# A change to a kernel

A Trainium2 kernel in Tile. Each change is traced through the code before it is run; then its result is given, and at the end why.

## The inputs

From the reference program:

~~~python
kernel_name = 'mk_gnn_resnorm_d4_gnn_r32_69cb88'
~~~

The reference program's inputs, by name, type and shape:

~~~text
x: float32 [3125, 128]
src: int32 [103125]
dst: int32 [103125]
edge_weight: float32 [103125]
L0_gnn_weight: float32 [128, 128]
L0_gnn_b: float32 [128]
L1_gnn_W: float32 [128, 128]
L1_gnn_att_src: float32 [4, 32]
L1_gnn_att_dst: float32 [4, 32]
L1_gnn_gat_bias: float32 [128]
L1_gnn_skip_W: float32 [128, 128]
L1_gnn_skip_b: float32 [128]
L1_gnn_ln_g: float32 [128]
L1_gnn_ln_b: float32 [128]
L2_gnn_Wq: float32 [128, 128]
L2_gnn_Wk: float32 [128, 128]
L2_gnn_Wv: float32 [128, 128]
L2_gnn_Wo: float32 [128, 128]
L3_gnn_w1_l: float32 [128, 256]
L3_gnn_w1_r: float32 [128, 256]
L3_gnn_b1: float32 [256]
L3_gnn_w2_l: float32 [256, 128]
L3_gnn_w2_r: float32 [256, 128]
L3_gnn_b2: float32 [128]
~~~

## The kernel

This version passes the check below. Parts that the changes do not touch are left out, as marked.

~~~python
from contextlib import ExitStack
import concourse.bass as bass
from concourse import mybir
from concourse.masks import make_identity
from concourse._compat import with_exitstack
F32 = mybir.dt.float32
BF16 = mybir.dt.bfloat16
I32 = mybir.dt.int32
AF = mybir.ActivationFunctionType
OP = mybir.AluOpType
AX = mybir.AxisListType
PSUM = bass.MemoryType.PSUM
P = 128
N = 3125
NB = 25
NP = NB * P
# ... lines 17 to 19 left out
G = 4
# ... lines 21 to 27 left out
EPS = 1e-5
# ... lines 29 to 32 left out
):
    nc = tc.nc
    cst = ctx.enter_context(tc.tile_pool(name="cst", bufs=1))
    dram = ctx.enter_context(tc.tile_pool(name="dram", bufs=1, space=bass.MemoryType.DRAM))
    table = dram.tile([NT, 2], F32, name="table")
    cd = dram.tile([NB, P, NP], F32, name="cd")
    ctd = dram.tile([NB, P, NP], F32, name="ctd")
    ident = cst.tile([P, P], F32, name="ident")
# ... lines 41 to 44 left out
    deg = cst.tile([P, NB], F32, name="deg")
# ... lines 46 to 53 left out
    def after_all(d, those):
        for e in those:
            info = mybir.DependencyInfo(mybir.DependencyClass.Sync, mybir.DependencyReason.DATA)
            tc.add_manual_dep(d.ins, e.ins.name, info, reason="additions to the table")
    with ExitStack() as st:
        ep = st.enter_context(tc.tile_pool(name="ep", bufs=1))
# ... lines 60 to 91 left out
        order = ep.tile([P, (2 * G - 1) * P], F32, name="order")
# ... lines 93 to 157 left out
    def copy(o, i):
        evac[0] ^= 1
        if evac[0]:
            nc.scalar.copy(o, i)
        else:
            nc.vector.tensor_copy(o, i)
    def transposed(ps, o, i):
        for b0, n in GB:
# ... lines 166 to 170 left out
        for b0, n in GB:
# ... lines 172 to 179 left out
        for b0, n in GB:
# ... lines 181 to 189 left out
    def layer_norm(o, i):
        with tc.tile_pool(name="ln", bufs=1) as lp:
            bs = lp.tile([P, NB, 6], F32, name="bs")
            mv = lp.tile([P, NB, 2], F32, name="mv")
# ... lines 194 to 197 left out
            sd = lp.tile([P, NB], F32, name="sd")
# ... lines 199 to 203 left out
    with ExitStack() as st:
        fp = st.enter_context(tc.tile_pool(name="fp0", bufs=1))
        cp = st.enter_context(tc.tile_pool(name="cp0", bufs=2))
# ... lines 207 to 213 left out
        for i in range(NB):
            cw = cp.tile([P, NP, 2], F32, name="cw")
# ... lines 216 to 226 left out
    with ExitStack() as st:
        lp = st.enter_context(tc.tile_pool(name="lp1", bufs=1))
        asr = lp.tile([P, H, NP], F32, name="asr")
        adc = lp.tile([P, NB, H], F32, name="adc")
        with tc.tile_pool(name="fp1", bufs=1) as fp, tc.tile_pool(name="ps1", bufs=4, space=PSUM) as ps:
# ... lines 232 to 248 left out
        cp = st.enter_context(tc.tile_pool(name="cp1", bufs=2))
        sp = st.enter_context(tc.tile_pool(name="sp1", bufs=3))
        ps = st.enter_context(tc.tile_pool(name="ps1b", bufs=4, space=PSUM))
        ap = st.enter_context(tc.tile_pool(name="ap1", bufs=2, space=PSUM))
        def counts(i):
            cc = cp.tile([P, NP], F32, name="cc")
            nc.sync.dma_start(cc, cd[i])
            own = cc[:, i * P : (i + 1) * P]
            nc.vector.tensor_tensor(own, own, ident, OP.add)
            no = cp.tile([P, NP], BF16, name="no")
            nc.gpsimd.tensor_scalar(no, cc, 0.0, -BIG, OP.is_equal, OP.mult)
            z = sp.tile([P, H], F32, name="z")
            return cc, no, z
# ... lines 262 to 317 left out
    scale = float(P) ** -0.5
    with ExitStack() as st:
        lp = st.enter_context(tc.tile_pool(name="lp2", bufs=1))
        qT = lp.tile([P, NP], F32, name="qT")
        kT = lp.tile([P, NP], F32, name="kT")
        with tc.tile_pool(name="fp2", bufs=1) as fp, tc.tile_pool(name="ps2", bufs=4, space=PSUM) as ps:
# ... lines 324 to 330 left out
        cp = st.enter_context(tc.tile_pool(name="cp2", bufs=2))
        sp = st.enter_context(tc.tile_pool(name="sp2", bufs=3))
# ... lines 333 to 335 left out
        for i in range(NB):
# ... lines 337 to 357 left out
            ct = cp.tile([P, NB, P], F32, name="ct")
            for b0, n in GB:
                tr = ps.tile([P, 512], F32, name="tr")
                for k in range(n):
                    nc.tensor.transpose(tr[:, k * P : (k + 1) * P], cc[:, (b0 + k) * P : (b0 + k + 1) * P], ident)
                copy(ct[:, b0 : b0 + n, :].rearrange("p b d -> p (b d)"), tr[:, : n * P])
            nc.sync.dma_start(ctd[:, :, i * P : (i + 1) * P].rearrange("b p d -> p b d"), ct)
            for b0, n in GB:
                tr = ps.tile([P, 512], F32, name="tr")
                for k in range(n):
                    nc.tensor.transpose(tr[:, k * P : (k + 1) * P], t[:, (b0 + k) * P : (b0 + k + 1) * P], ident)
                eT = sp.tile([P, 512], F32, name="eT")
                copy(eT[:, : n * P], tr[:, : n * P])
# ... lines 371 to 376 left out
    with ExitStack() as st:
        fp = st.enter_context(tc.tile_pool(name="fp3", bufs=1))
        cp = st.enter_context(tc.tile_pool(name="cp3", bufs=3))
# ... lines 380 to 382 left out
        nc.vector.tensor_scalar(rdeg, deg, 1.0, None, OP.max)
        nc.vector.reciprocal(rdeg, rdeg)
        rdr = fp.tile([P, NP], F32, name="rdr")
        for b0, n in GB:
            t = ps.tile([P, 512], F32, name="tr")
            for k in range(n):
                nc.tensor.transpose(t[:, k * P : (k + 1) * P], rdeg[:, b0 + k : b0 + k + 1].to_broadcast([P, P]), ident)
            copy(rdr[:, b0 * P : (b0 + n) * P], t[:, : n * P])
        def mean(o, i):
            acc = ap.tile([P, len(CH), 512], F32, name="acc")
            for b in range(NB):
                ct = cp.tile([P, NP], F32, name="ct")
                nc.sync.dma_start(ct, ctd[b])
                for k, (c, n) in enumerate(CH):
                    nc.tensor.matmul(acc[:, k, :n], i[:, b, :], ct[:, c : c + n], start=(b == 0), stop=(b == NB - 1))
            for k, (c, n) in enumerate(CH):
# ... lines 399 to 404 left out
        for f in range(2):
            for c, n in CH:
# ... lines 407 to 409 left out
                nc.scalar.activation(uT[:, f, c : c + n], t[:, :n], AF.Relu, bias=b1[:, f : f + 1])
        for b0, n in GB:
# ... lines 412 to 418 left out
            copy(nm[:, b0 : b0 + n, :].rearrange("p b d -> p (b d)"), t[:, : n * P])
        vT = fp.tile([P, NP], F32, name="vT")
        for c, n in CH:
# ... lines 422 to 424 left out
            copy(vT[:, c : c + n], t[:, :n])
        mean(aT, nm)
        nc.vector.tensor_tensor(aT, aT, vT, OP.add)
        nc.scalar.activation(aT, aT, AF.Sigmoid, bias=b2)
# ... lines 429 to 432 left out
ER = 816
EW = 256
WN = 5
NW = 640
NG = 5
BW = 16
# ... lines 439 to 444 stand in the diff
UP = 2.0**60
GM = 40.0
IG = [(0, 4), (4, 7), (11, 7), (18, 7)]
QG = [(0, 13), (13, 12)]
LN = N - (NB - 1) * P
GT = [(0, 4), (4, 4), (8, 4), (12, 4), (16, 4), (20, 2), (22, 2), (24, 1)]
# ... lines 451 to 455 left out
):
    nc = tc.nc
    cst = ctx.enter_context(tc.tile_pool(name="f_cst", bufs=1))
    dram = ctx.enter_context(tc.tile_pool(name="f_dram", bufs=1, space=bass.MemoryType.DRAM))
    td = dram.tile([P * ER // 16, 48], F32, name="td")
    ctd = dram.tile([NB, P, NP], BF16, name="f_ctd")
    wd = dram.tile([NP, NP], F32, name="wd")
    ident = cst.tile([P, P], F32, name="f_ident")
    make_identity(nc, ident)
    ident_b = cst.tile([P, P], BF16, name="ident_b")
    nc.vector.tensor_copy(ident_b, ident)
# ... lines 467 to 469 left out
    deg = cst.tile([P, NB], F32, name="f_deg")
    good = cst.tile([P, 4], F32, name="good")
    rr = [0]
    def copy(o, i):
        rr[0] ^= 1
        if rr[0]:
            nc.scalar.copy(o, i)
        else:
            nc.vector.tensor_copy(o, i)
    def load(name, ap, shape):
        t = cst.tile(shape, F32, name=name)
        with tc.issue_after(x_load.ins):
# ... lines 482 to 487 left out
    def split3(pool, o, i, shape, name, room=None):
        nc.scalar.copy(o(0), i)
        t = pool.tile(room or shape, F32, name=name + "1")[:, 0 : shape[1]]
        nc.vector.tensor_tensor(t, i, o(0), OP.subtract)
        nc.scalar.copy(o(1), t)
        u = pool.tile(room or shape, F32, name=name + "2")[:, 0 : shape[1]]
        nc.vector.tensor_tensor(u, t, o(1), OP.subtract)
        nc.scalar.copy(o(2), u)
    xw = cst.tile([P, NB, P], F32, name="f_xw")
    lp0 = ctx.enter_context(tc.tile_pool(name="f_lp0", bufs=2))
    zero = ctx.enter_context(ExitStack())
    zps = zero.enter_context(tc.tile_pool(name="f_zps", bufs=1, space=PSUM))
    front = ctx.enter_context(ExitStack())
    kp = front.enter_context(tc.tile_pool(name="kp", bufs=2))
    op_ = front.enter_context(tc.tile_pool(name="f_oh", bufs=2))
    of_ = front.enter_context(tc.tile_pool(name="f_of", bufs=6))
    ep = front.enter_context(tc.tile_pool(name="f_ep", bufs=1))
    cps = front.enter_context(tc.tile_pool(name="f_cps", bufs=3, space=PSUM))
    ramp = ep.tile([P, P], BF16, name="ramp")
    thr = ep.tile([P, NG], F32, name="thr")
    row_i = ep.tile([P, NG], I32, name="row_i")
    RR = ER // 16
    with ExitStack() as st:
        ea = st.enter_context(tc.tile_pool(name="f_ea", bufs=1))
        src_i = ea.tile([P, ER], I32, name="f_src_i")
        dst_i = ea.tile([P, ER], I32, name="f_dst_i")
# ... lines 514 to 516 left out
        for t, v, pad, eng in ((dst_i, dst, 8000, nc.sync), (src_i, src, 0, nc.scalar), (w_f, ew, 0, nc.sync)):
            nc.vector.memset(t[96:P, :], pad)
            body = v[0 : full * ER].rearrange("(p k) -> p k", k=ER)
            eng.dma_start(t[0:96, :], body[0:96, :])
            eng.dma_start(t[96:full, :], body[96:full, :])
            eng.dma_start(t[full : full + 1, 0:rest], v[full * ER : E].rearrange("(p k) -> p k", p=1))
        thr_i = ea.tile([P, NG], I32, name="thr_i")
        nc.gpsimd.iota(thr_i, pattern=[[P * KW, NG]], base=0, channel_multiplier=KW)
        thw_i = ea.tile([P, NW], I32, name="thw_i")
        nc.gpsimd.iota(thw_i, pattern=[[KW, NW]], base=0, channel_multiplier=0)
        base_i = ea.tile([P, 1], I32, name="base_i")
        nc.gpsimd.iota(base_i, pattern=[[0, 1]], base=0, channel_multiplier=RR)
        ramp_i = ea.tile([P, P], I32, name="f_ramp_i")
        nc.gpsimd.iota(ramp_i, pattern=[[1, P]], base=0, channel_multiplier=0)
        nc.vector.tensor_copy(thr, thr_i)
# ... lines 532 to 536 left out
        nc.vector.tensor_copy(diff[:, 0:1], ident[:, 0:1])
        nc.vector.tensor_tensor(diff[:, 1:], ident[:, 1:], ident[:, 0 : P - 1], OP.subtract)
        c_r = ea.tile([P, RR], I32, name="c_r")
        nc.vector.tensor_scalar(c_r, src_i.rearrange("p (a k) -> p a k", k=16)[:, :, 0], 7, None, OP.arith_shift_right)
        nc.vector.scalar_tensor_tensor(
            rk[:, 0:RR], dst_i.rearrange("p (a k) -> p a k", k=16)[:, :, 0], float(NB), c_r, OP.mult, OP.add
# ... lines 543 to 547 left out
        c_i = ea.tile([P, ER], I32, name="c_i")
        def rows(i):
            return i.rearrange("p (a k) -> p a k", k=16)
        dk = zps.tile([P, RR + 1], F32, name="dk", tag="acc0")
        nc.tensor.matmul(dk, diff, rk, start=True, stop=True)
        drk = ea.tile([P, RR + 1], F32, name="drk")
        nc.scalar.copy(drk, dk)
# ... lines 555 to 557 left out
        nc.vector.tensor_scalar(c_i, src_i, 7, None, OP.arith_shift_right)
        nc.vector.scalar_tensor_tensor(tab[:, :, 0, :], rows(dst_i), float(NB), rows(c_i), OP.mult, OP.add)
        nc.vector.scalar_tensor_tensor(tab[:, :, 1, :], rows(c_i), -float(P), rows(src_i), OP.mult, OP.add)
        nc.scalar.copy(tab[:, :, 2, :], rows(w_f))
        tdv = td.rearrange("(p a) k -> p (a k)", p=P)
        for h, eng in ((0, nc.sync), (64, nc.scalar)):
            eng.dma_start(tdv[h : h + 64, :], tab[h : h + 64].rearrange("p a t k -> p (a t k)"))
        less = ea.tile([P, NG, RR], F32, name="less")
        nc.vector.tensor_tensor(less, wr[:, :, 0:RR], thr[:, :, None].to_broadcast([P, NG, RR]), OP.is_lt)
        cnt = ea.tile([P, NG], F32, name="cnt")
        nc.vector.tensor_reduce(cnt, less, AX.X, OP.add)
        nc.vector.tensor_tensor(cnt, cnt, wr[:, :, RR], OP.add)
        nc.vector.tensor_scalar(cnt, cnt, 1.0, 0.0, OP.subtract, OP.max)
        nc.vector.tensor_scalar(row_i, cnt, float((P * ER - EW) // 16), None, OP.min)
        nc.vector.tensor_copy(ramp, ramp_i)
    egs = []
    for g in range(NG):
        eg = ep.tile([P, EW // 16, 3, 16], F32, name="eg", bufs=3)
        got = nc.gpsimd.indirect_dma_start(
            out=eg.rearrange("p a t k -> p (a t k)"), out_offset=None, in_=td,
            in_offset=bass.IndirectOffsetOnAxis(ap=row_i[:, g : g + 1], axis=0),
        )
        egs.append(eg)
        if g == 1:
            with tc.issue_after(got.ins):
                nc.gpsimd.memset(x[:, 0:1, 0:1], 0.0)
# ... lines 584 to 638 stand in the diff
    nc.gpsimd.memset(l0_br, 0.0)
    nc.scalar.dma_start(l0_br[0:1, :], l0_b.rearrange("(o k) -> o k", o=1))
    l1_wt = load("f_l1_wt", l1_w, [P, P])
    l1_swt = load("f_l1_swt", l1_sw, [P, P])
    gb_row = row("f_gb_row", l1_gb, P)
    sb_row = row("f_sb_row", l1_sb, P)
    g_row = row("f_g_row", l1_g, P)
# ... lines 646 to 648 left out
    for s, a in enumerate((l1_as, l1_ad)):
        for h in range(H):
            with tc.issue_after(x_load.ins):
# ... lines 652 to 655 left out
    wot = load("f_wo", l2_wo, [P, P])
    w1l = load("f_w1l", l3_w1l, [P, 2 * P])
    w1r = load("f_w1r", l3_w1r, [P, 2 * P])
    b1 = column("f_b1", l3_b1, 2 * P)
    w2l = load("f_w2l", l3_w2l.rearrange("(f p) d -> p f d", p=P), [P, 2, P])
    w2r = load("f_w2r", l3_w2r.rearrange("(f p) d -> p f d", p=P), [P, 2, P])
    b2 = row("f_b2", l3_b2, P)
# ... lines 663 to 668 stand in the diff
        for name, w in (("l1", l1_wt), ("q", wqt), ("k", wkt), ("v", wvt)):
            t = zps.tile([P, P], F32, name="trw", tag="acc3")
            nc.tensor.transpose(t, w, ident)
            tw[name] = ep.tile([P, P], F32, name="tw_" + name)
            nc.scalar.copy(tw[name], t)
        t = zps.tile([P, P], F32, name="trw", tag="acc3")
        nc.tensor.matmul(t[:, 0 : 2 * H], tw["l1"], att, start=True, stop=True)
        nc.scalar.copy(watt, t[:, 0 : 2 * H])
        t = zps.tile([P, P], F32, name="trw", tag="acc3")
        nc.tensor.matmul(t, tw["q"], tw["k"], start=True, stop=True)
        nc.scalar.copy(wyv[:, 0:P], t)
        t = zps.tile([P, P], F32, name="trw", tag="acc3")
        nc.tensor.matmul(t, tw["v"], wot, start=True, stop=True)
        nc.scalar.copy(wyv[:, P:], t)
    def xw_of(b0, n):
        t = zps.tile([P, 512], F32, name="trx", tag="acc0")
        for k in range(n):
            nc.tensor.transpose(t[:, k * P : (k + 1) * P], x[:, b0 + k, :], ident)
        xT = ep.tile([P, 512], F32, name="f_xTb", bufs=2)
        nc.scalar.copy(xT[:, : n * P], t[:, : n * P])
# ... lines 689 to 691 left out
        nc.scalar.copy(xw[:, b0 : b0 + n, :].rearrange("p b d -> p (b d)"), t[:, : n * P])
    def layer_norm(lp, o, i, blocks, scalar=False):
        b0, n = blocks
        bs = lp.tile([P, n, 6], F32, name="bs")
        mv = lp.tile([P, n, 2], F32, name="mv")
        for b in range(n):
            nc.vector.bn_stats(bs[:, b, :], i[:, b0 + b, :])
        for b in range(n):
            nc.vector.bn_aggr(mv[:, b, :], bs[:, b, :])
        sd = lp.tile([P, n], F32, name="sd")
        nc.vector.tensor_scalar(sd, mv[:, :, 1], EPS, None, OP.add)
        nc.scalar.activation(sd, sd, AF.Sqrt)
        nc.vector.reciprocal(sd, sd)
        if scalar:
            ms = lp.tile([P, n], F32, name="ms")
            nc.vector.scalar_tensor_tensor(ms, mv[:, :, 0], -1.0, sd, OP.mult, OP.mult)
            for b in range(n):
                nc.scalar.activation(
                    o[:, b0 + b, :], i[:, b0 + b, :], AF.Identity, bias=ms[:, b : b + 1], scale=sd[:, b : b + 1]
                )
            return
        for b in range(n):
            nc.vector.tensor_scalar(o[:, b0 + b, :], i[:, b0 + b, :], mv[:, b, 0:1], sd[:, b : b + 1], OP.subtract, OP.mult)
# ... lines 715 to 726 stand in the diff
            for j in range(h, h + m):
                todo.append(lambda j=j, a=cw[:, j - h, :]: nc.tensor.matmul(
                    accs[j // 4][:, j % 4, :], a, xw[:, i, :], start=False,
                    stop=(i == NB - 1 and (j % 4 == 3 or j == n - 1)), skip_group_check=True,
                ))
        return todo
# ... lines 733 to 755 stand in the diff
        def twos(k):
            k = k[:, b % 8, :, :, :].rearrange("p q w t -> p (q w) t")
            return k[:, :, None, :].to_broadcast([P, 2 * BW, P // 2, 2])
        def some(s):
            if b < NBT - 1:
                return [slice(0, 2 * BW if s < 2 else BW)]
            return [slice(0, LW)] + ([slice(BW, BW + LW)] if s < 2 else [])
        def packed(o, ww):
            return o[:, ww].rearrange("p w (a t) -> p w a t", t=2)
        for o, k in ((ohd, kd2), (ohc, kc2)):
            for ww in some(0):
                nc.vector.tensor_tensor(
                    packed(o, ww), twos(k)[:, ww],
                    ramp.rearrange("p (a t) -> p a t", t=2)[:, None, :, :].to_broadcast(
                        [P, ww.stop - ww.start, P // 2, 2]
                    ),
                    OP.is_equal,
                )
        wod = []
# ... lines 775 to 783 stand in the diff
                nc.scalar.activation(wod[2][:, BW + w, :], ohd[:, BW + w, :], AF.Copy, scale=w3[:, 1, at : at + 1])
# ... lines 785 to 803 stand in the diff
                nc.gpsimd.memset(cs[:, :, ((SB - 1) * BW + LW) * WN :], 0.0)
        ws = sp.tile([P, BW, P], F32, name="ws")
        for k in range(0, nw, 4):
            cp = cps.tile([P, 4, P], F32, name="cp", tag="cw")
            wp = cps.tile([P, 4, P], F32, name="wp", tag="cw")
            for j in range(4):
                for q in range(2):
                    w = q * BW + k + j
                    nc.tensor.matmul(
                        cp[:, j, 0:KW], ohd[:, w, :], ohc[:, w, 0:KW], start=(j == 0 and q == 0), stop=(j == 3 and q == 1),
                        skip_group_check=True,
                    )
            for j in range(4):
                for q in range(2):
                    w = q * BW + k + j
                    for s in range(3):
                        nc.tensor.matmul(
                            wp[:, j, :], ohc[:, w, :], wod[s][:, w, :], start=(j == 0 and q == 0 and s == 0),
                            stop=(j == 3 and q == 1 and s == 2), skip_group_check=True,
                        )
            i0 = (b % SB) * BW * WN + k * WN
            nc.scalar.copy(
                cs[:, :, i0 : i0 + 4 * WN].rearrange("p c (w i) -> p c w i", i=WN),
                cp[:, :, 0:KW].rearrange("p w (i c) -> p c w i", c=NB),
            )
# ... lines 829 to 851 stand in the diff
        if b == 2:
            products_of_weights()
# ... lines 854 to 869 stand in the diff
        t = ps.tile([P, 512], F32, name="tr", tag=tag)
        for k in range(n):
            nc.tensor.transpose(t[:, k * P : (k + 1) * P], x[:, b0 + k, :], ident)
        copy(xT[:, b0 * P : (b0 + n) * P], t[:, : n * P])
    lp = ctx.enter_context(tc.tile_pool(name="f_p12", bufs=1))
    xT = lp.tile([P, NP], F32, name="f_xT")
    self_ = lp.tile([P, NB, H, C + 1], F32, name="self_")
    vo = self_.rearrange("p b h c -> p b (h c)")
    nq = lp.tile([P, NB], F32, name="nq")
    nm = lp.tile([P, len(QG)], F32, name="f_nm")
# ... lines 880 to 885 left out
    def step():
        todo = [f for k, f in due if k <= now[0]]
        due[:] = [(k, f) for k, f in due if k > now[0]]
        for f in todo:
# ... lines 890 to 893 left out
    def highest(sp, v, n):
        t = bank()
        nc.tensor.transpose(t[0:n, 0:P], v, ident)
# ... lines 897 to 900 left out
        nc.vector.tensor_scalar(d, ident[:, 0:n], m[:, 0:1], None, OP.mult)
# ... lines 902 to 906 left out
    def norm1(sp, i, i0, n):
        bs = sp.tile([P, 13, 6], F32, name="bs1")[:, 0:n]
        mv = sp.tile([P, 13, 2], F32, name="mv1")[:, 0:n]
        for b in range(n):
            nc.vector.bn_stats(bs[:, b, :], i[:, i0 + b, :])
        for b in range(n):
            nc.vector.bn_aggr(mv[:, b, :], bs[:, b, :])
        sd = sp.tile([P, 13], F32, name="sd1")[:, 0:n]
        nc.vector.tensor_scalar(sd, mv[:, :, 1], EPS, None, OP.add)
        nc.scalar.activation(sd, sd, AF.Sqrt)
        return sp, mv, sd
    def norm2(state, o, i, i0, n):
        sp, mv, sd = state
        nc.vector.reciprocal(sd, sd)
        ms = sp.tile([P, 13], F32, name="ms1")[:, 0:n]
        nc.vector.scalar_tensor_tensor(ms, mv[:, :, 0], -1.0, sd, OP.mult, OP.mult)
        for b in range(n):
            nc.scalar.activation(
                o[:, i0 + b, :], i[:, i0 + b, :], AF.Identity, bias=ms[:, b : b + 1], scale=sd[:, b : b + 1]
            )
    def turn2(junk, b):
        t = bank()
        def one():
            nc.tensor.transpose(t[:, 0:P], x[:, b, :], ident)
            copy(xT[:, b * P : (b + 1) * P], t[:, 0:P])
# ... lines 932 to 936 left out
    def bound2(sp, q):
        i0, n = QG[q]
        mq = sp.tile([P, 1], F32, name="mq")
        nc.vector.tensor_reduce(mq, nq[:, i0 : i0 + n], AX.X, OP.max)
        d = highest(sp, mq, 1)
        def rest():
            mm = sp.tile([P, 1], F32, name="mm")
            spread(d, 1, mm)
            nc.scalar.activation(mm, mm, AF.Sqrt)
            nc.vector.tensor_scalar(nm[:, q : q + 1], mm, -1.0001, None, OP.mult)
        later(1, rest)
    def finish1(sp, g, gap):
        i0, n = IG[g]
        rs = r[:, i0 : i0 + n, :]
        xs = x[:, i0 : i0 + n, :]
# ... lines 952 to 980 left out
    with ExitStack() as st:
# ... lines 982 to 996 left out
        fp = st.enter_context(tc.tile_pool(name="f_fp1", bufs=2))
# ... lines 998 to 1003 left out
        for a, (b0, n) in zip(acc1, left):
# ... lines 1005 to 1086 left out
        cp = st.enter_context(tc.tile_pool(name="f_cp1", bufs=6))
        mp = st.enter_context(tc.tile_pool(name="f_mp1", bufs=8))
        dp = st.enter_context(tc.tile_pool(name="f_dp1", bufs=2))
        sp = st.enter_context(tc.tile_pool(name="f_sp1", bufs=2))
        for g, (b0, n) in enumerate(left):
# ... lines 1092 to 1113 left out
        def masks(g, hp, c):
            i0, n = IG[g]
# ... lines 1116 to 1122 left out
            ct = cp.tile([P, 7 * P], BF16, name="ct1")
            nc.sync.dma_start(ct[:, : n * P], ctd[c, :, i0 * P : (i0 + n) * P])
            ms = []
            for h in (hp, hp + 1):
                at = adrs[g, hp][:, h - hp, : n * P]
# ... lines 1128 to 1138 left out
        def products(acc, g, hp, c, k):
            ct, ms = ready_[g, hp, c]
            def out_(a, z):
                return acc[k][:, 0 : 2 * HW].rearrange("p (h s c) -> p h s c", s=3, c=PW)[:, :, :, a:z]
            nc.tensor.matmul(
                out_(F1, PW), ct[:, k * P : (k + 1) * P], vp[:, c, hp : hp + 2, :, 2 * F1 : V1],
                start=(c == 0), stop=False, skip_group_check=True,
            )
            for j in range(2):
                nc.tensor.matmul(
                    out_(0, 2 * F1)[:, j], ms[j][:, k * P : (k + 1) * P], vp[:, c, hp + j, :, 0 : 2 * F1],
                    start=False, stop=(c == NB - 1 and j == 1), skip_group_check=True,
# ... lines 1151 to 1157 left out
        def sums(acc, g, hp):
            i0, n = IG[g]
            pool = lp if (g, hp) == (len(IG) - 1, H - 2) else sp
# ... lines 1161 to 1167 left out
            fbb = [fb[:, s, i0 : i0 + n, hp : hp + 2, None].to_broadcast([P, n, 2, F1]) for s in range(2)]
# ... lines 1169 to 1171 left out
            nc.gpsimd.tensor_tensor(hi, hi, self_[:, i0 : i0 + n, hp : hp + 2, :], OP.add)
            if hp == 0:
                nc.gpsimd.tensor_copy(deg[:, i0 : i0 + n], nz[:, :, 0, 2 * F1])
            last = pool is lp
            def quotients():
                rz = pool.tile([P, 7, 2], F32, name="rz")[:, 0:n]
                nc.vector.tensor_scalar(rz, hi[:, :, :, C], 1e-38, None, OP.max)
                nc.vector.reciprocal(rz, rz)
# ... lines 1180 to 1182 left out
                rh = r[:, i0 : i0 + n, hp * C : (hp + 2) * C].rearrange("p b (h c) -> p b h c", c=C)
# ... lines 1184 to 1189 left out
        for x_, (g, hp, c) in enumerate(items):
            i0, n = IG[g]
            if (g, hp, c) == (1, 0, 0):
                zero.close()
# ... lines 1194 to 1201 left out
            if c == (2 if g else 0) and hp == (0 if g else H - 2):
                later(0, lambda: skips(i0, i0 + n))
# ... lines 1204 to 1213 left out
                    products(acc, g, hp, c, k)
            elif c == NB - 1:
                for k in range(n):
                    products(acc, g, hp, NB - 2, k)
                    products(acc, g, hp, NB - 1, k)
                sums(acc, g, hp)
# ... lines 1220 to 1226 stand in the diff
        o = p3.tile([P, n, 3, P], BF16, name=f"ip{g}")
        split3(lp, lambda s: o[:, :, s, :], i, [P, n, P], "is", [P, 4, P])
        return o
    scale = float(P) ** -0.5
    with ExitStack() as st:
        l2 = st.enter_context(tc.tile_pool(name="f_lp2", bufs=1))
        yT = l2.tile([P, NP], F32, name="yT")
        cp = st.enter_context(tc.tile_pool(name="f_cp2", bufs=3))
# ... lines 1235 to 1238 left out
        def turned_y(a, n):
            t = bank()
            nc.tensor.matmul(t[:, :n], wyv[:, 0:P], xT[:, a : a + n], start=True, stop=True)
            copy(yT[:, a : a + n], t[:, :n])
        def degrees():
            nc.vector.tensor_scalar(rdeg, deg, 1.0, None, OP.max)
            nc.vector.reciprocal(rdeg, rdeg)
            rd_ = dram.tile([NB, P], F32, name="rd_")
            t = bank()
            nc.tensor.transpose(t[0:NB, 0:P], rdeg, ident)
            rt = l2.tile([NB, P], F32, name="rt")
            nc.scalar.copy(rt, t[0:NB, 0:P])
# ... lines 1251 to 1255 left out
        def scores(q, c):
            i0, n = QG[q]
            w = min(n * P, N - i0 * P)
            ct = cp.tile([P, 13 * P], BF16, name="ct2")
            nc.sync.dma_start(ct[:, :w], ctd[c, :, i0 * P : i0 * P + w])
# ... lines 1261 to 1265 left out
            for a in range(0, w, m):
                s = ss.tile([P, 512], F32, name="s")
                nc.tensor.matmul(
                    s[:, :m], xT[:, c * P : (c + 1) * P], yT[:, i0 * P + a : i0 * P + a + m], start=True, stop=True
                )
                nc.scalar.activation(e[:, a : a + m], s[:, :m], AF.Exp, bias=nm[:, q : q + 1], scale=scale)
                nc.vector.tensor_tensor(e[:, a : a + m], e[:, a : a + m], ct[:, a : a + m], OP.mult)
            es[q, c] = e
        def products2(acc, q, c, k):
            nc.tensor.matmul(
                acc[k // 3][:, (k % 3) * (P + 1) : (k % 3 + 1) * (P + 1)], es[q, c][:, k * P : (k + 1) * P],
                vo[:, c, 0 : P + 1], start=(c == 0 and k % 3 == 0),
                stop=(c == NB - 1 and (k % 3 == 2 or k == QG[q][1] - 1)), skip_group_check=True,
            )
        def finish2(q):
            i0, n = QG[q]
            halves = [(i0, n // 2), (i0 + n // 2, n - n // 2)]
# ... lines 1283 to 1286 left out
            def two(h):
# ... lines 1288 to 1290 left out
                elif q == 0:
# ... lines 1292 to 1300 left out
        acc = None
        for x_, (q, c) in enumerate(items):
            i0, n = QG[q]
            if c == 0:
                acc = [ap.tile([P, 512], F32, name=f"acc2_{k}") for k in range((n + 2) // 3)]
            step()
# ... lines 1307 to 1313 stand in the diff
            if x_ + 1 < len(items):
                scores(*items[x_ + 1])
            if c < NB - 2:
                for k in range(n):
                    products2(acc, q, c, k)
            elif c == NB - 1:
# ... lines 1320 to 1324 left out
                for k0 in range(0, n, 3):
# ... lines 1326 to 1329 left out
                    nc.vector.reciprocal(z[:, 0:m], z[:, 0:m])
                    for j in range(m):
                        b = i0 + k0 + j
# ... lines 1333 to 1339 left out
    with ExitStack() as st:
        fp = st.enter_context(tc.tile_pool(name="f_fp3", bufs=1))
        cp = st.enter_context(tc.tile_pool(name="f_cp3", bufs=HB + 1))
        lp = st.enter_context(tc.tile_pool(name="f_lp3", bufs=2))
# ... lines 1344 to 1349 left out
        for g in range(3, len(GB)):
            b0, n = GB[g]
            ips[g] = in_parts(lp, g, x[:, b0 : b0 + n, :])
        def counts(b):
            ct = cp.tile([P, NP], BF16, name="ct3")
            nc.sync.dma_start(ct, ctd[b])
            return ct
        acc = [ap.tile([P, 512], F32, name=f"acc3_{k}") for k in range(len(CN))]
        def add1(ct, b, k):
            c, n = CN[k]
            for s in range(3):
                done = nc.tensor.matmul(
                    acc[k][:, :n], ips[b // 4][:, b % 4, s, :], ct[:, c : c + n], start=(b == 0 and s == 0),
                    stop=(b == NB - 1 and s == 2),
# ... lines 1364 to 1370 stand in the diff
                with tc.issue_after(done.ins):
                    turned(ps, xT, *GB[(b - 3) // 2])
            if b == 18:
                sd = fp.tile([P, 1], F32, name="f_sumdeg")
                nc.vector.tensor_reduce(sd, deg, AX.X, OP.add)
                t = ps.tile([P, 512], F32, name="tr")
                nc.tensor.matmul(t[:, 0:1], ones, sd, start=True, stop=True)
                nc.vector.tensor_scalar(good[:, 2:3], t[:, 0:1], float(E), None, OP.is_equal)
# ... lines 1379 to 1381 left out
        last = {b: counts(b) for b in range(NB - HB, NB)}
        ups = {}
        def hidden(k):
            c, n = CN[k]
            for f in range(2):
# ... lines 1387 to 1389 left out
                nc.scalar.activation(uT[:, f, c : c + n], t[:, :n], AF.Relu, bias=b1[:, f : f + 1])
# ... lines 1391 to 1399 left out
        def around(g):
            ups[g] = in_parts(lp, g, second(ap.tile([P, 512], F32, name=f"acc3_{g}"), g, w2l))
# ... lines 1402 to 1418 left out
        acc = [ap.tile([P, 4, P], F32, name=f"acc3_{g}") for g in range(len(GT) - 1)]
        acc.append(ps.tile([P, 4, P], F32, name="acc3_end", tag="tr"))
        def add2(ct, b, g):
            b0, n = GT[g]
            for j in range(n):
                for s in range(3):
                    nc.tensor.matmul(
                        acc[g][:, j, :], ct[:, (b0 + j) * P : (b0 + j + 1) * P], ups[b // 4][:, b % 4, s, :],
                        start=(b == 0 and s == 0 and j == 0), stop=(b == NB - 1 and s == 2 and j == n - 1),
                        skip_group_check=True,
                    )
        for b in range(NB - HB):
            ct = counts(b)
            for g in range(len(GT)):
                add2(ct, b, g)
        last = {b: counts(b) for b in range(NB - HB, NB)}
        mv = fp.tile([P, NB, 2], F32, name="mv3")
        sg = {}
        def sigmoid(g):
            b0, n = GT[g]
            t = lp.tile([P, 4, P], F32, name="t3")[:, 0:n]
            for j in range(n):
                nc.vector.scalar_tensor_tensor(
                    t[:, j, :], acc[g][:, j, :], rdeg[:, b0 + j : b0 + j + 1], v[:, b0 + j, :], OP.mult, OP.add
# ... lines 1443 to 1495 stand in the diff
    fl = ctx.enter_context(tc.tile_pool(name="fl", bufs=1))
    flag = fl.tile([1, 1], I32, name="flag")
    fast_path(tc, flag, *args)
    ok = nc.values_load(flag[0:1, 0:1], min_val=0, max_val=1, skip_runtime_bounds_check_because="a comparison's result")
    with tc.If(ok == 0):
        general_path(tc, *args)
# ... lines 1502 to 1507 left out
def kernel(**inputs):
# ... lines 1509 to 1518 left out
    for i, (shape, dtype) in enumerate(_OUTS):
# ... lines 1520 to 1525 left out
~~~

## The check

Each version is built for the chip and then run in the instruction-level simulator with its race detector on. The run must end, and the outputs must be finite and agree with the reference within bounds. A version can fail by a data race, a semaphore race, a deadlock, NaN or inf, wrong values, a read of memory that it has not written, or a refusal by the build. The simulator fills memory that was never written with NaN and refuses most reads of bytes that still belong to an earlier tile. Tile gives a tile its slot at its first write; tiles of one tag take their slots in the order in which the code first writes them, while other ready work may be reordered; a deadlock over slots is found when the kernel is built. The race detector takes semaphore waits and drains, with what follows from them, as order. Queue order serves between TensorE's matmuls and transposes, except in the row-tile case below; on another engine it does not order a compute instruction's write after an earlier compute instruction's read, whatever the distance. It also counts as data races, when nothing orders them, two engines on one PSUM bank and 32-partition quadrant, reads included; two matmuls from different row tiles of one tiling mode into one bank and quadrant; and two Pool instructions in which different Q7 cores both read or both write the same 16 partitions, the cores being counted from each operand's start partition. A wait on an engine's compute instruction covers its earlier compute instructions. Most reads of SBUF or PSUM bytes last written under another tensor's name are refused, padding included.

## Change 1, to the kernel above

~~~diff
--- before.py
+++ after.py
@@ -439,6 +439,9 @@
 KW = WN * NB
 NBT = NW // BW
 LW = 4
+NL = (NBT - 1) * BW + LW
+Z5 = 5
+ZB = 6
 Z0 = 20
 V1 = 100
 GA = 80.0
@@ -584,55 +587,60 @@
                 nc.gpsimd.memset(x[:, NF, :], 0.0)
     x_load = nc.sync.dma_start(x[:, 0:NF, :], x_in[0 : NF * P, :].rearrange("(b p) d -> p b d", p=P))
     nc.sync.dma_start(x[0:NR, NF, :], x_in[NF * P : N, :])
-    marked = []
-    def columns_of(g, behind=()):
-        with ExitStack() as q:
-            for i in behind:
-                q.enter_context(tc.issue_after(i.ins))
-            return columns_of_(egs[g], g)
-    def columns_of_(eg, g):
-        kic = ep.tile([P, EW], F32, name="kic", bufs=2)
-        nc.vector.tensor_scalar(
-            kic.rearrange("p (a k) -> p a k", k=16), eg[:, :, 0, :], thr[:, g : g + 1], None, OP.subtract
-        )
-        nc.vector.memset(kic[:, EW - 1 : EW], -1.0)
-        kid = ep.tile([P, EW], F32, name="kid", bufs=2)
-        nc.vector.tensor_copy(kid.rearrange("p (a k) -> p a k", k=16), eg[:, :, 1, :])
-        wei = ep.tile([P, EW], F32, name="wei", bufs=2)
-        nc.scalar.copy(wei.rearrange("p (a k) -> p a k", k=16), eg[:, :, 2, :])
-        return kid, kic, wei
-    def keys_of(kid, kic, wei):
+    def key_steps(g):
+        eg = egs[g]
+        kic = ep.tile([P, EW], F32, name="kic")
+        kid = ep.tile([P, EW], F32, name="kid")
+        wei = ep.tile([P, EW], F32, name="wei")
+        k_ = ep.tile([P, 4, P], BF16, name="k_")
+        w_ = ep.tile([P, 2, P], F32, name="w_")
         kd2 = kp.tile([P, P // BW, 2, BW, 2], BF16, name="kd2")
         kc2 = kp.tile([P, P // BW, 2, BW, 2], BF16, name="kc2")
         w2 = [kp.tile([P, P // BW, 2, BW, 2], BF16, name=f"w2_{s}") for s in range(3)]
-        k_ = ep.tile([P, 4, P], BF16, name="k_")
-        w_ = ep.tile([P, 2, P], F32, name="w_")
-        t = cps.tile([P, 4, P], F32, name="t", tag="cw")
-        for h in range(2):
-            nc.tensor.transpose(t[:, h, :], kid[:, h * P : (h + 1) * P], ident)
-            nc.tensor.transpose(t[:, 2 + h, :], kic[:, h * P : (h + 1) * P], ident)
-        nc.scalar.copy(k_, t)
-        t = cps.tile([P, 4, P], F32, name="t", tag="cw")
-        for h in range(2):
-            nc.tensor.transpose(t[:, h, :], wei[:, h * P : (h + 1) * P], ident)
-        nc.scalar.copy(w_, t[:, 0:2, :])
+        wt = ep.tile([P, 2, P], F32, name="wt")
+        wu = kp.tile([P, 2, P], F32, name="wu")
+        keys[g] = kd2, kc2, w2, wu
         def each(i, h):
             return i[:, h, :].rearrange("p (b w) -> p b w", w=BW)
         def pairs(i, h):
             return each(i, h)[:, :, :, None].to_broadcast([P, P // BW, BW, 2])
-        wt = ep.tile([P, 2, P], F32, name="wt", bufs=2)
-        wu = kp.tile([P, 2, P], F32, name="wu")
-        for h in range(2):
-            copy(kd2[:, :, h, :, :], pairs(k_, h))
-            copy(kc2[:, :, h, :, :], pairs(k_[:, 2:, :], h))
-            nc.scalar.copy(w2[0][:, :, h, :, :], pairs(w_, h))
-        for s, (i, o) in enumerate(((w_, wt), (wt, wu))):
+        def columns():
+            nc.vector.tensor_scalar(
+                kic.rearrange("p (a k) -> p a k", k=16), eg[:, :, 0, :], thr[:, g : g + 1], None, OP.subtract
+            )
+            nc.vector.memset(kic[:, EW - 1 : EW], -1.0)
+            nc.vector.tensor_copy(kid.rearrange("p (a k) -> p a k", k=16), eg[:, :, 1, :])
+            nc.scalar.copy(wei.rearrange("p (a k) -> p a k", k=16), eg[:, :, 2, :])
+        def turn():
+            t = cps.tile([P, 4, P], F32, name="t", tag="cw")
+            for h in range(2):
+                nc.tensor.transpose(t[:, h, :], kid[:, h * P : (h + 1) * P], ident)
+                nc.tensor.transpose(t[:, 2 + h, :], kic[:, h * P : (h + 1) * P], ident)
+            nc.scalar.copy(k_, t)
+            t = cps.tile([P, 4, P], F32, name="t", tag="cw")
+            for h in range(2):
+                nc.tensor.transpose(t[:, h, :], wei[:, h * P : (h + 1) * P], ident)
+            nc.scalar.copy(w_, t[:, 0:2, :])
+        def twice():
+            for h in range(2):
+                nc.scalar.copy(kd2[:, :, h, :, :], pairs(k_, h))
+                nc.vector.tensor_copy(kc2[:, :, h, :, :], pairs(k_[:, 2:, :], h))
+                nc.scalar.copy(w2[0][:, :, h, :, :], pairs(w_, h))
+        def less(s, i, o):
             for h in range(2):
                 nc.vector.tensor_tensor(each(o, h), each(i, h), w2[s][:, :, h, :, 0], OP.subtract)
-                ready_k = nc.scalar.copy(w2[s + 1][:, :, h, :, :], pairs(o, h))
-        marked[:] = [ready_k]
-        return kd2, kc2, w2, wu
-    keys = {0: keys_of(*columns_of(0))}
+        def part(s, o):
+            for h in range(2):
+                nc.scalar.copy(w2[s][:, :, h, :, :], pairs(o, h))
+        return [
+            columns, turn, twice, lambda: less(0, w_, wt), lambda: part(1, wt), lambda: less(1, wt, wu),
+            lambda: part(2, wu),
+        ]
+    keys = {}
+    for step_ in key_steps(0):
+        step_()
+    none = ep.tile([P, 10 * NB], F32, name="none")
+    nc.vector.memset(none, 0.0)
     l0_wt = cst.tile([P, P], F32, name="f_l0_wt")
     nc.scalar.dma_start(l0_wt, l0_w)
     l0_br = cst.tile([P, P], F32, name="l0_br")
@@ -663,6 +671,11 @@
     watt = cst.tile([P, 2 * H], F32, name="watt")
     wyv = cst.tile([P, 2 * P], F32, name="wyv")
     both = cst.tile([P, P], F32, name="f_both")
+    for i in range(NL * WN, NP, 10):
+        with tc.issue_after(x_load.ins):
+            nc.sync.dma_start(
+                wd[i : i + 10, :].rearrange("i k -> (i k)").rearrange("(p k) -> p k", p=P), none
+            )
     def products_of_weights():
         nc.gpsimd.tensor_tensor(both, gb_row, sb_row, OP.add)
         tw = {}
@@ -715,12 +728,12 @@
     def bias0(acc, n):
         for j in range(n):
             nc.tensor.matmul(acc[:, j, :], ones, l0_br, start=(j == 0), stop=False, skip_group_check=True)
-    def adds0(pool, i, accs, blocks):
+    def adds0(pool, i, accs, blocks, w=10):
         b0, n = blocks
         todo = []
-        for h in range(0, n, 10):
-            m = min(10, n - h)
-            cw = pool.tile([P, min(10, n), P], F32, name="cw")[:, 0:m]
+        for h in range(0, n, w):
+            m = min(w, n - h)
+            cw = pool.tile([P, min(w, n), P], F32, name="cw")[:, 0:m]
             nc.sync.dma_start(
                 cw.rearrange("p c d -> p (c d)"), wd[i * P : (i + 1) * P, (b0 + h) * P : (b0 + h + m) * P]
             )
@@ -733,23 +746,30 @@
     def add0(*args):
         for f in adds0(*args):
             f()
+    def adds5(k):
+        i, h = divmod(k, Z0 // Z5)
+        cw = zp.tile([P, Z5, P], F32, name="cw")
+        nc.sync.dma_start(
+            cw.rearrange("p c d -> p (c d)"), wd[i * P : (i + 1) * P, h * Z5 * P : (h + 1) * Z5 * P]
+        )
+        return [
+            lambda j=j: nc.tensor.matmul(
+                acc0[(h * Z5 + j) // 4][:, (h * Z5 + j) % 4, :], cw[:, j, :], xw[:, i, :], start=False,
+                stop=(i == NB - 1 and (h * Z5 + j) % 4 == 3), skip_group_check=True,
+            )
+            for j in range(Z5)
+        ]
     def end0(acc, b0, n):
         t = lp0.tile([P, 4, P], F32, name="r0")
         nc.vector.scalar_tensor_tensor(
             t[:, 0:n, :], acc[:, 0:n, :], 0.0, x[:, b0 : b0 + n, :], OP.max, OP.add
         )
         layer_norm(lp0, x[:, b0 : b0 + n, :], t, (0, n), True)
-    zp = front.enter_context(tc.tile_pool(name="f_zp", bufs=3))
+    zp = front.enter_context(tc.tile_pool(name="f_zp", bufs=ZB))
     sp = front.enter_context(tc.tile_pool(name="f_stg", bufs=2))
     SB = 2
     wv_ = wd.rearrange("(w i) (c d) -> w (i c) d", i=WN, d=P)
-    NL = (NBT - 1) * BW + LW
-    none = ep.tile([P, 10 * NB], F32, name="none")
     def make(b):
-        if b % 8 == 1 and b < NBT - 8:
-            keys[b // 8 + 1] = columns_of(b // 8 + 1, marked)
-        if b % 8 == 3 and b < NBT - 8:
-            keys[b // 8 + 1] = keys_of(*keys[b // 8 + 1])
         kd2, kc2, w2, w3 = keys[b // 8]
         ohd = op_.tile([P, 2 * BW, P], BF16, name="ohd")
         ohc = op_.tile([P, 2 * BW, P], BF16, name="ohc")
@@ -775,9 +795,8 @@
         for s in range(3):
             f = of_.tile([P, 2 * BW, P], BF16, name="wod")
             for ww in some(s):
-                made = nc.vector.tensor_tensor(packed(f, ww), packed(ohd, ww), twos(w2[s])[:, ww], OP.mult)
+                nc.vector.tensor_tensor(packed(f, ww), packed(ohd, ww), twos(w2[s])[:, ww], OP.mult)
             wod.append(f)
-        marked[1:] = [made]
         def more(k):
             for w in range(k, k + 4):
                 at = (b % 8) * BW + w
@@ -785,19 +804,30 @@
         return ohd, ohc, wod, more
     cs = None
     acc0 = None
-    done = 0
+    loads = 0
+    added = 0
     todo = []
-    soon = []
+    steps = []
     order = None
     cur = make(0)
     for k in range(0, BW, 4):
         cur[3](k)
     for b in range(NBT):
+        if b == 3:
+            order = ExitStack()
+            order.enter_context(
+                tc.manual_schedule(
+                    engines={mybir.EngineType.PE, mybir.EngineType.DVE, mybir.EngineType.Activation, mybir.EngineType.SP}
+                )
+            )
         ohd, ohc, wod, _ = cur
         cur = make(b + 1) if b + 1 < NBT else None
         nw = BW if b < NBT - 1 else LW
-        todo += soon
-        soon.clear()
+        if b % 8 == 1 and b < NBT - 8:
+            steps = key_steps(b // 8 + 1)
+        at = b % 8 if b < NBT - 8 else 0
+        if at in (1, 4, 5):
+            steps[{1: 0, 4: 3, 5: 5}[at]]()
         if b % SB == 0:
             cs = sp.tile([P, NB, SB * BW * WN], BF16, name="cs")
             if b + SB == NBT:
@@ -829,23 +859,15 @@
             if cur and (b + 1 < NBT - 1 or k < LW):
                 cur[3](k)
             nc.scalar.copy(ws[:, k : k + 4, :], wp)
-            m = 4 if k == 4 else 3
+            m = min(4 if k == 4 else 3, len(todo))
             for f in todo[:m]:
                 f()
             del todo[:m]
+            added += m
+            if (at, k) in ((2, 4), (3, 4), (5, 4), (6, 4)):
+                steps[{2: 1, 3: 2, 5: 4, 6: 6}[at]]()
         for a, e in ((0, 112), (112, KW)):
-            stored = nc.sync.dma_start(wv_[b * BW : b * BW + nw, a:e, :].rearrange("w k d -> k w d"), ws[a:e, 0:nw, :])
-        if b == 6:
-            nc.vector.memset(none, 0.0)
-            for i in range(NL * WN, NP, 10):
-                with tc.issue_after(stored.ins):
-                    nc.sync.dma_start(
-                        wd[i : i + 10, :].rearrange("i (p k) -> p i k", p=P), none.rearrange("p (i k) -> p i k", k=NB)
-                    )
-        if b % SB == SB - 1:
-            i0 = (b - SB + 1) * BW * WN
-            eng = nc.scalar if b == NBT - 1 else nc.sync
-            eng.dma_start(ctd[:, :, i0 : i0 + SB * BW * WN].rearrange("c d i -> d c i"), cs)
+            nc.sync.dma_start(wv_[b * BW : b * BW + nw, a:e, :].rearrange("w k d -> k w d"), ws[a:e, 0:nw, :])
         if b < 2:
             for blocks in GB[4 * b : 4 * b + 4]:
                 xw_of(*blocks)
@@ -854,16 +876,19 @@
             acc0 = [zps.tile([P, 4, P], F32, name=f"acc{k}", tag=f"acc{k}") for k in range(Z0 // 4)]
             for a in acc0:
                 bias0(a, 4)
-            order = ExitStack()
-            order.enter_context(tc.manual_schedule(engines={mybir.EngineType.PE}))
-        while acc0 and (done + 1) * P <= (b - 1) * BW * WN:
-            soon += adds0(zp, done, acc0, (0, Z0))
-            done += 1
-    for f in todo + soon:
+        while b > 2 and (loads // (Z0 // Z5) + 1) * P <= b * BW * WN and loads < added // Z5 + ZB:
+            todo += adds5(loads)
+            loads += 1
+        if b % SB == SB - 1:
+            i0 = (b - SB + 1) * BW * WN
+            nc.sync.dma_start(ctd[:, :, i0 : i0 + SB * BW * WN].rearrange("c d i -> d c i"), cs)
+    order.close()
+    for f in todo:
         f()
-    order.close()
-    for i in range(done, NB):
-        add0(zp, i, acc0, (0, Z0))
+    while loads < NB * Z0 // Z5:
+        for f in adds5(loads):
+            f()
+        loads += 1
     front.close()
     r = xw
     def turned(ps, xT, b0, n, tag="tr"):
@@ -1220,7 +1245,7 @@
     p3 = ctx.enter_context(tc.tile_pool(name="f_p3", bufs=1))
     rdeg = p3.tile([P, NB], F32, name="f_rdeg")
     rdr = p3.tile([P, NP], F32, name="f_rdr")
-    ct0 = p3.tile([P, NP], BF16, name="f_ct0")
+    ct0 = [p3.tile([P, NP], BF16, name=f"f_ct0_{b}") for b in range(2)]
     ips = {}
     def in_parts(lp, g, i):
         n = GB[g][1]
@@ -1307,7 +1332,8 @@
             if (q, c) == (0, 3):
                 degrees()
             if (q, c) == (1, 12):
-                nc.sync.dma_start(ct0, ctd[0])
+                for b in range(2):
+                    nc.sync.dma_start(ct0[b], ctd[b])
             if q == 0 and NB - 4 <= c < NB - 1:
                 a = split + (c - NB + 4) * 512
                 turned_y(a, min(512, N - a))
@@ -1364,7 +1390,7 @@
                 )
             return done
         for b in range(NB - HB):
-            ct = counts(b) if b else ct0
+            ct = counts(b) if b > 1 else ct0[b]
             for k in range(len(CN)):
                 done = add1(ct, b, k)
             if 3 <= b < 17 and b % 2:
@@ -1443,53 +1469,95 @@
                 )
             nc.scalar.activation(t, t, AF.Sigmoid)
             sg[g] = t
+        def total(g):
+            b0, n = GT[g]
+            nc.vector.tensor_tensor(r[:, b0 : b0 + n, :], sg[g], x[:, b0 : b0 + n, :], OP.add)
         def moments(g):
             b0, n = GT[g]
-            nc.vector.tensor_tensor(r[:, b0 : b0 + n, :], sg[g], x[:, b0 : b0 + n, :], OP.add)
             bs = lp.tile([P, 4, 6], F32, name="bs3")
+            return [
+                lambda j=j: nc.vector.bn_stats(bs[:, j, :], r[:, b0 + j, :]) for j in range(n)
+            ] + [lambda j=j: nc.vector.bn_aggr(mv[:, b0 + j, :], bs[:, j, :]) for j in range(n)]
+        def some(name, n, d=F32):
+            return lp.tile([P, 8], d, name=name)[:, 0:n]
+        def roots(b0, n):
+            va = some("var3", n)
+            half = some("half3", n, I32)
+            sd = some("sd3", n)
+            t = some("newton", n)
+            ms = some("ms3", n)
             for j in range(n):
-                nc.vector.bn_stats(bs[:, j, :], r[:, b0 + j, :])
-            for j in range(n):
-                nc.vector.bn_aggr(mv[:, b0 + j, :], bs[:, j, :])
-        def normal(b0, n, by_v=()):
-            va = lp.tile([P, 8], F32, name="var3")[:, 0:n]
-            nc.vector.tensor_scalar(va, mv[:, b0 : b0 + n, 1], EPS, None, OP.add)
-            half = lp.tile([P, 8], I32, name="half3")[:, 0:n]
-            nc.vector.tensor_scalar(half, va.bitcast(I32), 1, None, OP.arith_shift_right)
-            sd = lp.tile([P, 8], F32, name="sd3")[:, 0:n]
-            nc.vector.tensor_scalar(sd.bitcast(I32), half, -1.0, float(0x5F3759DF), OP.mult, OP.add)
-            t = lp.tile([P, 8], F32, name="newton")[:, 0:n]
-            for _ in range(3):
-                nc.vector.tensor_tensor(t, sd, sd, OP.mult)
-                nc.vector.scalar_tensor_tensor(t, t, -0.5, va, OP.mult, OP.mult)
-                nc.vector.scalar_tensor_tensor(sd, t, 1.5, sd, OP.add, OP.mult)
-            ms = lp.tile([P, 8], F32, name="ms3")[:, 0:n]
-            nc.vector.scalar_tensor_tensor(ms, mv[:, b0 : b0 + n, 0], -1.0, sd, OP.mult, OP.mult)
-            for j in range(n):
-                b = b0 + j
-                if b in by_v:
-                    nc.vector.tensor_scalar(x[:, b, :], r[:, b, :], sd[:, j : j + 1], ms[:, j : j + 1], OP.mult, OP.add)
+                by[b0 + j] = sd[:, j : j + 1], ms[:, j : j + 1]
+            return [
+                lambda: nc.vector.tensor_scalar(va, mv[:, b0 : b0 + n, 1], EPS, None, OP.add),
+                lambda: nc.vector.tensor_scalar(half, va.bitcast(I32), 1, None, OP.arith_shift_right),
+                lambda: nc.vector.tensor_scalar(sd.bitcast(I32), half, -1.0, float(0x5F3759DF), OP.mult, OP.add),
+            ] + [
+                lambda: nc.vector.tensor_tensor(t, sd, sd, OP.mult),
+                lambda: nc.vector.scalar_tensor_tensor(t, t, -0.5, va, OP.mult, OP.mult),
+                lambda: nc.vector.scalar_tensor_tensor(sd, t, 1.5, sd, OP.add, OP.mult),
+            ] * 3 + [
+                lambda: nc.vector.scalar_tensor_tensor(ms, mv[:, b0 : b0 + n, 0], -1.0, sd, OP.mult, OP.mult),
+            ]
+        def scaled(b0, n, on_v=False):
+            for b in range(b0, b0 + n):
+                sd, ms = by[b]
+                if on_v:
+                    nc.vector.tensor_scalar(x[:, b, :], r[:, b, :], sd, ms, OP.mult, OP.add)
                 else:
-                    nc.scalar.activation(
-                        x[:, b, :], r[:, b, :], AF.Identity, bias=ms[:, j : j + 1], scale=sd[:, j : j + 1]
-                    )
+                    nc.scalar.activation(x[:, b, :], r[:, b, :], AF.Identity, bias=ms, scale=sd)
+        def store(b0, n):
             m = min(n, NF - b0)
-            nc.sync.dma_start(out[b0 * P : (b0 + m) * P, :].rearrange("(b p) d -> p b d", p=P), x[:, b0 : b0 + m, :])
             if m < n:
                 nc.sync.dma_start(out[NF * P : N, :], x[0:NR, NF, :])
+            nc.sync.dma_start(out[b0 * P : (b0 + m) * P, :].rearrange("(b p) d -> p b d", p=P), x[:, b0 : b0 + m, :])
+        def mixed(*lists):
+            for k in range(max(len(l) for l in lists)):
+                for l in lists:
+                    if k < len(l):
+                        l[k]()
+        by = {}
+        chain = []
         with tc.manual_schedule(engines={mybir.EngineType.DVE, mybir.EngineType.Activation}):
             for g in range(len(GT)):
                 for b in range(NB - HB, NB):
                     add2(last[b], b, g)
                 sigmoid(g)
                 if g == 2:
-                    normal(0, 8)
+                    chain = roots(0, 8)
+                elif g == 3:
+                    scaled(0, 4)
                 elif g == 4:
-                    normal(8, 8)
+                    chain = roots(8, 8)
+                    scaled(4, 4)
+                    store(0, 8)
                 elif g == 5:
-                    normal(16, 4)
-                moments(g)
-            normal(20, 5, (NB - 2, NB - 1))
+                    scaled(8, 4)
+                elif g == 6:
+                    chain = roots(16, 4)
+                    scaled(12, 2)
+                mixed(chain[:4])
+                total(g)
+                mixed(moments(g), chain[4:])
+                chain = []
+            n = 5
+            va = some("var3", n)
+            sd = some("sd3", n)
+            nc.scalar.activation(some("root3", 1), deg[:, 0:1], AF.Sqrt)
+            scaled(14, 2)
+            store(8, 8)
+            nc.vector.tensor_scalar(va, mv[:, 20:25, 1], EPS, None, OP.add)
+            nc.scalar.activation(sd, va, AF.Sqrt)
+            scaled(16, 4, True)
+            store(16, 4)
+            nc.vector.reciprocal(sd, sd)
+            ms = some("ms3", n)
+            nc.vector.scalar_tensor_tensor(ms, mv[:, 20:25, 0], -1.0, sd, OP.mult, OP.mult)
+            for j in range(n):
+                by[20 + j] = sd[:, j : j + 1], ms[:, j : j + 1]
+            scaled(20, 3)
+            scaled(23, 2, True)
+            store(20, 5)
 @with_exitstack
 def gnn_kernel(ctx, tc, *args):
     nc = tc.nc
~~~

### Trace

1. The hunks, in order.
   - Constants: `NL` moves up; `Z5 = 5` and `ZB = 6` are new.
   - `columns_of`/`keys_of` become `key_steps(g)`, seven closures over `kic`, `kid`, `wei`, `k_`, `w_`, `wt` (pool `ep`, one slot each) and `kd2`, `kc2`, `w2_0..2`, `wu` (pool `kp`, two slots). `keys` is filled by running all steps for g=0. `none` is set to zero early.
   - The zeros for the tail of `wd` are stored early.
   - `adds0` gets a width `w`; `adds5(k)` loads five blocks of `wd` into `cw` of `zp`, now `bufs=ZB`.
   - `make` loses its key building and `marked`.
   - The main loop gets counters `loads`, `added`, a manual schedule of PE, DVE, Activation and SP from b=3, and calls of single key steps by `at` and `(at, k)`.
   - The zeros at b=6 go; `ctd` stores move to the end of the trip, all on sync.
   - `ct0` becomes two tiles, loaded from `ctd[0]` and `ctd[1]`.
   - The last norm is split into `total`, `moments`, `roots`, `scaled`, `store`, with `var3`, `half3`, `sd3`, `newton`, `ms3`, `root3` in `lp`.

2. Key steps for g=0: `for step_ in key_steps(0): step_()` runs `columns, turn, twice, less(0, w_, wt), part(1, wt), less(1, wt, wu), part(2, wu)`. `twice` writes `kd2`, `kc2`, `w2[0]`. `less(0)` reads `w_` and `w2[0]`, writing `wt`. `part(1)` writes `w2[1]`. `less(1)` reads `wt` and `w2[1]`, writing `wu`. `part(2)` writes `w2[2]`. Every operand has a writer before it. `egs[0]` was filled by the gather loop. Group 0 is sound.

3. Key steps for g=1: are they run in that list order? NBT = 640/16 = 40, so `at = b % 8 if b < NBT - 8 else 0` is live for b up to 31.
   - b=1: `steps = key_steps(1)`, then `{1: 0, 4: 3, 5: 5}[1]` runs step 0, `columns`.
   - b=2, k=4: `{2: 1, 3: 2, 5: 4, 6: 6}[2]` runs step 1, `turn`.
   - b=3, k=4: step 2, `twice`, writes `kd2`, `kc2`, `w2[0]`.
   - b=4, before the k loop: step 3, `less(0, w_, wt)`. Its reads of `w_` (b=2) and `w2[0]` (b=3) have writers.
   - b=5, before the k loop: step 5, `less(1, wt, wu)`.
   - b=5, k=4: step 4, `part(1, wt)`.
   - b=6, k=4: step 6, `part(2, wu)`.
   So step 5 is issued before step 4.

4. What does step 5 read? `nc.vector.tensor_tensor(each(o, h), each(i, h), w2[s][:, :, h, :, 0], OP.subtract)` with s=1 reads `w2[1]` of group 1. Its only writer is `nc.scalar.copy(w2[s][:, :, h, :, :], pairs(o, h))` in `part(1, wt)`, i.e. step 4, later in the same trip. The call `if at in (1, 4, 5): steps[...]()` stands ahead of the k loop, and `(5, 4)` is reached within it, on the second k. Could the list be indexed differently? It has `columns, turn, twice` at 0 to 2, `less(0)` at 3, `part(1)` at 4, `less(1)` at 5 and `part(2)` at 6, so no.

5. Could a scheduler turn the two round? Dependencies follow code order: the read comes first and the copy counts as a write after it. At b=3 the manual schedule covering DVE and Activation was entered, so at b=5 those orders are as written. A reversal does not follow from any printed line.

6. Could the bytes have been written anyway? `w2_1` is a `kp` tag with two slots. Group 0's tile holds one and is still read by `make(6)` and `make(7)`, called at b=5 and b=6. Group 1's `w2[1]` is a separate tile, with no write so far; its slot is given at its first write, which is step 4. Whatever address the read would get, no instruction has written it under that tile's name. It is either never written (NaN) or another tile's bytes. The read is faulty on every schedule, at b=5, first on group 1, and again for groups 2 to 4.

7. `none` and `wd`: NL = 39·16+4 = 628, so `NL * WN` = 3140 and i takes 3140, 3150, ..., 3190: six stores of ten rows, 32000 elements, 128 × 250 = 10·NB per partition. Shapes agree; rows 0 to 3139 belong to the windows. The memset precedes the stores. Closed.

8. `adds5`: a slot is 5·128·4 = 2560 bytes, six of them 15360; formerly three of 10·512 = 5120, also 15360. Loads are gated by `loads < added // Z5 + ZB`, so load number L comes only after group L−6 was issued to PE; no slot wait can stand on later PE work. Rows: `(loads // 4 + 1) * 128 <= b * 80`, while trip b has stored through row 80(b+1). Blocks `h * 5 + j` for h up to 3 end at 19, matching Z0 = 20 and five banks. The stop flag at i = NB-1 falls on j%4 = 3. Closed.

9. `ct0`: one more [P, 3200] bf16 tile, 6400 bytes; the total cannot be formed from printed lines. `counts(b) if b > 1 else ct0[b]` uses both after their loads. `ctd` is complete by then.

10. Last norm: at g=2 `roots(0, 8)` needs moments of groups 0 and 1, done at trips 0 and 1. At g=4 `roots(8, 8)` needs groups 2 and 3. At g=6 `roots(16, 4)` needs group 4. With `lp` at two slots, the final `sd3` takes the slot of `roots(8, 8)`, whose last reader `scaled(14, 2)` is issued before `nc.scalar.activation(sd, va, AF.Sqrt)`. `by` entries are set when `roots` is called, before `scaled`. `store(20, 5)` has m = 4 with the tail row block stored separately. No fault shows.

11. Weighing: the space growth and slot rotation show nothing certain. The swapped steps 5 and 4 make DVE read `w2[1]` of group 1 before its only writer, deterministically at b=5. Wrong values or NaN downstream would come after that read. Forecast: refusal of a read of memory not yet written; a stop already in the build over the tile without a slot is the lesser alternative.

Verdict before the run: it reads memory that it has not written, or goes out of bounds (chance of passing: 4 in 100).

### Result

The version read memory that it had not written, or went out of bounds.

~~~text
RuntimeError: Attempt to read data for sbuf tensor w2_1_569 (id: 103) accessed memory that's uninitialized
~~~

## Trying a fix

Steps 3 and 4 found this fault. In `w2_1_569`, `w2_1` is the `kp` tile `w2[1]` that step 5 reads; 569 and id 103 only tell apart tensors. Step 4 must come first, after step 3: the second k of trip 4 is free.

~~~diff
--- before.py
+++ after.py
@@ -865,6 +865,6 @@
             del todo[:m]
             added += m
-            if (at, k) in ((2, 4), (3, 4), (5, 4), (6, 4)):
-                steps[{2: 1, 3: 2, 5: 4, 6: 6}[at]]()
+            if (at, k) in ((2, 4), (3, 4), (4, 4), (6, 4)):
+                steps[{2: 1, 3: 2, 4: 4, 6: 6}[at]]()
         for a, e in ((0, 112), (112, KW)):
             nc.sync.dma_start(wv_[b * BW : b * BW + nw, a:e, :].rearrange("w k d -> k w d"), ws[a:e, 0:nw, :])
~~~

The calls now run 0 to 6 in order: `less(0, w_, wt)` ahead of trip 4's k loop, `part(1, wt)` at its k = 4, `less(1, wt, wu)` in trip 5, `part(2, wu)` in trip 6, before `make(8)` in trip 7. Groups 2 to 4 follow suit. No tile is added, and the build had got through. What remains is a fault hidden behind this read, in the early zeros, the `adds5` loads or the last norm; none shows in the printed lines. Chance of passing: 86 in 100.

The patched version passed the check.

The pass confirms the order of the calls: the read of `w2[1]` now has its writer a trip earlier. It does not show a chip's result, as the patched version was not run on one. The patch cures the fault and gives up nothing of the change; only `part(1, wt)` moves. That 569 and id 103 "only tell apart tensors" rests on no printed line.

## Why change 1 failed

A read such as VectorE's here needs an earlier write under the same tile; the check refuses most reads of unwritten memory, and dependencies follow the order of the calls. Before the change `keys_of` kept that order: its loop over `s` wrote `w2[s + 1]` before the next subtraction read it.

A chip would be harmed too (not run): DVE would subtract whatever the slot held, so `wu` and the `w2[2]` copied from it would be wrong.

The trace in hindsight. The forecast before the first run was right. Steps 3 and 4 decided it: they followed `steps` through the trips and named the read's only writer. The recounts of 628 and 3140, of 250 elements per partition in six stores, of 2560, 15360 and 6400 bytes, and of the `sd3` slot order hold. Step 8 misstates the stop flag: with its own `j`, which counts within the five blocks, the code tests `(h * Z5 + j) % 4 == 3`, not j%4 = 3; the verdict did not turn on it.

The result settles the doubt of step 11: the build did not stop over the unwritten tile, and the refusal came as a read in the run. Step 9 left the space sum open; the build passed it. The end of step 10, m = 4, rests on `NF`, whose line is left out; the patched version passed with that store in it.

To carry over. When one function is cut into steps that a loop calls by index from several places, write the indices out in the order of execution over the trips and check that each step's inputs are written before it, by an earlier step or by other code.
